# A change to a kernel

A Trainium2 kernel in raw Bass. Each change is traced through the code before it is run; then its result is given, and at the end why.

## The inputs

From the reference program:

~~~python
kernel_name = 'mk_gnn_ffn_d2_gnn_r8_707b2c'
~~~

The reference program's inputs, by name, type and shape:

~~~text
x: float32 [6250, 256]
src: int32 [206250]
dst: int32 [206250]
edge_weight: float32 [206250]
L0_gnn_W: float32 [256, 256]
L0_gnn_att_src: float32 [4, 64]
L0_gnn_att_dst: float32 [4, 64]
L0_gnn_bias: float32 [256]
L0_ffn_Wr: float32 [256, 8]
L0_ffn_br: float32 [8]
L0_ffn_ln_g: float32 [8, 256]
L0_ffn_ln_b: float32 [8, 256]
L0_ffn_W1: float32 [8, 256, 1024]
L0_ffn_b1: float32 [8, 1024]
L0_ffn_W2: float32 [8, 1024, 256]
L0_ffn_b2: float32 [8, 256]
L1_gnn_W1: float32 [256, 256]
L1_gnn_b1: float32 [256]
L1_gnn_W2: float32 [256, 256]
L1_gnn_b2: float32 [256]
L1_ffn_W_gat: float32 [256, 16]
L1_ffn_att_src: float32 [4, 4]
L1_ffn_att_dst: float32 [4, 4]
L1_ffn_b_gat: float32 [16]
L1_ffn_ln_gamma: float32 [16]
L1_ffn_ln_beta: float32 [16]
L1_ffn_W1: float32 [4, 256, 512]
L1_ffn_b1: float32 [4, 512]
L1_ffn_W2: float32 [4, 512, 256]
L1_ffn_b2: float32 [4, 256]
L1_ffn_edge_index: int32 [2, 131072]
~~~

## The kernel

This version passes the check below. Parts that the changes do not touch are left out, as marked.

~~~python
from contextlib import ExitStack
import concourse.bass as bass
from concourse import mybir
F32 = mybir.dt.float32
I32 = mybir.dt.int32
U32 = mybir.dt.uint32
ALU = mybir.AluOpType
ACT = mybir.ActivationFunctionType
AX = mybir.AxisListType
P = 128
N = 6250
D = 256
# ... lines 13 to 17 left out
HEADS = 4
# ... lines 19 to 22 left out
GRP = 8
RINGS = 4
# ... lines 25 to 29 left out
E_FREE = 131072
NTF = E_FREE // P
NTS = NTF + NB - 1
SGF = NTS // GRP
NTT = NTS + NTF
TOP = 2
# ... lines 36 to 73 left out
def at_least(eng, sem, value):
    if not isinstance(value, int) or value > 0:
        eng.wait_ge(sem, value)
# ... lines 77 to 104 left out
def setup(sh, x):
    nc = sh.nc
    sh.X = sh.sb("X", [P, NB, D])
    sh.ident = sh.sb("ident", [P, P])
    sh.iota = sh.sb("iota", [P, P])
    sh.ones = sh.sb("ones", [P, P])
    sh.tri = sh.sb("tri", [P, P])
    sh.valid = sh.sb("valid", [P, NB])
    sh.lane = sh.sb("lane", [P, 1])
    s_x, s_cst, s_pre = sh.sem("x_loaded"), sh.sem("constants"), sh.sem("memsets")
    sh.x_ready = (s_x, 7 * 16)
    with Scope(nc) as sc:
        block = sc.block()
        @block.gpsimd
        def _(pool):
            pool.memset(sh.X[:, NB - 1, :], 0.0).then_inc(s_pre, 1)
            pool.memset(sh.ident[:, :], 0.0).then_inc(s_pre, 1)
            pool.memset(sh.ones[:, :], 1.0).then_inc(s_pre, 1)
            pool.memset(sh.valid[:, :], 1.0).then_inc(s_pre, 1)
            pool.iota(sh.iota[:, :], [[1, P]], base=0, channel_multiplier=0,
                      allow_small_or_imprecise_dtypes=True).then_inc(s_cst, 1)
            pool.iota(sh.lane[:, :], [[0, 1]], base=0, channel_multiplier=1,
# ... lines 127 to 130 left out
            pool.affine_select(out=sh.tri[:, :], in_=sh.ones[:, :], compare_op=ALU.is_gt, fill=0.0,
# ... lines 132 to 142 left out
    def __init__(self, sh, sc, tag, mean_rstd, x_ready=None):
        self.sh, self.out, self.x_ready = sh, mean_rstd, x_ready
# ... lines 145 to 179 left out
def project_nodes(sh, tag, stats, weight, ncols, att=None, table=None, table_cols=0, keep=None, keep_from=0,
# ... lines 181 to 187 left out
    with Scope(nc) as sc:
# ... lines 189 to 286 left out
        def _(a):
            @every_round(a)
            def _(it):
                for u in range(U7):
# ... lines 291 to 296 left out
                    if turned_rows is not None:
                        a.activation(turned_rows[:, bass.ds(i, 1)].rearrange("p a c m -> p (a c) m"), pT[u % 2][:, :, :],
                                     ACT.Copy).then_inc(s["kept_turned"], 1)
                    a.activation(XT[:, u % 2, :, :], pT[u % 2][:, :, :], ACT.Copy).then_inc(s["xt"], 1)
        @block.tensor
        def _(pe):
# ... lines 303 to 313 left out
            def product(it, u):
                i = it * U7 + u
                pe.wait_ge(s["xt"], i + 1)
                for done, used in (("ev", table), ("kept", keep)):
                    if used is not None:
                        at_least(pe, s[done], i - 3 if u >= 4 else it * U7)
                for c in range(KC):
                    m = pe.matmul(pO[u % 4][:, :], XT[:, u % 2, c, :], W[:, c, :], start=(c == 0), stop=(c == KC - 1))
                m.then_inc(s["mm"], 1)
            pe.wait_ge(s["fold"] if att else s["w"], 4 * KC if att else 16)
            @every_round(pe)
            def _(it):
                turn(it, 0)
                for u in range(U7):
                    if u + 1 < U7:
                        turn(it, u + 1)
                    product(it, u)
# ... lines 331 to 333 left out
def plan_steps(sh, first_dst, edges, planned, planned_block, stats):
    nc = sh.nc
    s = {n: sh.sem(f"plan_{n}") for n in ("first", "iota", "op", "start", "sums", "tile", "float", "turned", "out",
# ... lines 337 to 342 left out
    with Scope(nc) as sc:
# ... lines 344 to 373 left out
        def _(pool):
            for out, pattern, mult in ((PI, [[0, 1]], 1), (ROW, [[1, NS]], 0), (COL, [[P, SCH]], 1)):
                pool.iota(out[:, :], pattern, base=0, channel_multiplier=mult,
                          allow_small_or_imprecise_dtypes=True).then_inc(s["iota"], 1)
# ... lines 378 to 384 left out
        def _(v):
# ... lines 386 to 389 left out
            v.wait_ge(s["iota"], 3)
# ... lines 391 to 397 left out
            then(v.tensor_tensor(hit, COL[:, :].unsqueeze(2).broadcast_to([P, SCH, P]),
                                 pJ[:, :].unsqueeze(1).broadcast_to([P, SCH, P]), ALU.is_ge))
# ... lines 400 to 415 left out
                    if a == 0:
                        v.tensor_copy(OSRC[:, cols], out).then_inc(s["out"], 1)
                    elif a == 1:
                        v.scalar_tensor_tensor(OUT[:, 0, cols], BF[:, cols], -float(P), out, ALU.mult,
                                               ALU.add).then_inc(s["out"], 1)
                    else:
                        v.tensor_copy(OUT[:, 1, cols], out).then_inc(s["out"], 1)
        block.scalar(norm.on_scalar)
        @block.tensor
        def _(pe):
            pe.wait_ge(s["start"], 1)
            pe.matmul(pJ[:, :], sh.ones[:, :], DIAG[:, :], start=True, stop=True)
            for q in range(4):
                m = pe.matmul(pB[:, q, 0:HB], sh.ones[:, :], GE[:, q * HB:(q + 1) * HB], start=True, stop=True)
            m.then_inc(s["sums"], 1)
            for bk in range(NBK):
                for a in range(NA):
                    n = bk * NA + a
                    if n >= 2:
                        pe.wait_ge(s["out"], n - 1)
                    if a < 2:
                        pe.wait_ge(s["float"], bk * 2 + a + 1)
                    else:
                        pe.wait_ge(s_got[bk], 16 * NA * (min(SCH, (bk + 1) * BK) - bk * BK))
                    for c in range(bk * BK, min(SCH, bk * BK + BK)):
                        rows = RF[:, a, c, :] if a < 2 else RAW[:, a, c, :].bitcast(F32)
                        m = pe.transpose(pT[n % 2][:, (c - bk * BK) * P:(c - bk * BK + 1) * P], rows, sh.ident[:, :])
                    m.then_inc(s["turned"], 1)
class EdgeSort:
    SWEEP = (NB + 1) // 2
    def __init__(self, sh, layer, src_t, dst_t, slots):
        self.sh, self.src_t, self.dst_t, self.slots = sh, src_t, dst_t, slots
        self.ADDR = layer.sb("sort_ADDR", [P, NTF], I32)
        self.PAIR = layer.sb("sort_PAIR", [P, NTF, 2], I32)
        self.FIRST = layer.sb("sort_FIRST", [P, NB + 1])
        self.s_placed = [sh.lasting_sem(f"sort_placed{j}") for j in range(2)]
        self.next = 0
    def over_x(self, block, n, dt=F32):
        ap = self.sh.X[:, block:block - (-n // D), :].rearrange("p i d -> p (i d)")[:, 0:n]
        return ap if dt == F32 else ap.bitcast(dt)
    def place(self, pool, count=NTF):
        for t in range(self.next, min(NTF, self.next + count)):
            j = t // GRP % 2
            if t >= 2 * GRP and t % GRP == 0:
                pool.wait_ge(self.s_placed[j], t // GRP // 2 * GRP * 16)
            pool.indirect_dma_start(self.slots, bass.IndirectOffsetOnAxis(
                ap=self.ADDR[:, t:t + 1].bitcast(U32), axis=0), self.PAIR[:, t, :], None).then_inc(self.s_placed[j], 16)
        self.next = min(NTF, self.next + count)
def graph_pass(sh, tag, planned, planned_block, table, width, acc, acc_zeroed, gather_done, rounds0, keep=None, gmax=None,
               sort=None, place=0):
    nc = sh.nc
    attend = keep is not None
    ranking = attend and sort is not None
    RND = SG // RINGS
    HG = GRP // 2
    BANKS = 4
    AHEAD = 2
    names = ["loaded", "onehot", "added"]
    if attend:
        names += ["staged", "slots_free", "iota", "part", "copied", "z", "lr", "arg", "p", "pcol", "gp"]
    else:
        names.append("sum")
    if ranking:
        names += ["prep", "rank0", "dist", "eq", "scan", "scan_seen", "rank", "prefix", "base", "addr"]
    s = {n: sh.sem(f"{tag}_{n}") for n in names}
    with Scope(nc) as sc:
        if ranking:
            IDX, REL, BLK = sort.over_x(7, NS, I32), sort.over_x(14, NS), sort.over_x(21, NS, I32)[0:1, :]
            HI, RANK, SCAN = sort.over_x(28, NTF), sort.over_x(44, NTF), sort.over_x(40, NTF)
            EQ = [sort.over_x(32, NTF), sort.over_x(36, NTF)]
            SRC, DST, TI = EQ[0].bitcast(I32), SCAN.bitcast(I32), EQ[1].bitcast(I32)
            KEY = sc.sb(f"{tag}_KEY", [P, NB + 1])
            CNT = sc.sb(f"{tag}_CNT", [P, NB + 1])
            BASE = sc.sb(f"{tag}_BASE", [P, NB + 1])
            TB = sc.sb(f"{tag}_TB", [P, NB + 1], I32)
        else:
            IDX = sc.sb(f"{tag}_IDX", [P, NS], I32)
            REL = sc.sb(f"{tag}_REL", [P, NS])
            BLK = sc.sb(f"{tag}_BLK", [1, NS], I32)
        WT = sc.sb(f"{tag}_WT", [P, NS]) if not attend else None
        STG = sc.sb(f"{tag}_STG", [P, RINGS, GRP], I32) if attend else None
        G = sc.sb(f"{tag}_G", [P, RINGS, GRP, width])
        S = sc.sb(f"{tag}_S", [P, RINGS, GRP, P])
        if attend:
            pM = [sc.ps(f"{tag}_pM{j}", [P, 512]) for j in range(BANKS)]
        else:
            pM = [sc.ps(f"{tag}_pM{j}", [P, HG, width]) for j in range(BANKS)]
        if attend:
            ST = sc.sb(f"{tag}_ST", [P, GRP, P])
            PAIRS = GRP // 2
            Z = sc.sb(f"{tag}_Z", [P, 2, 2, GRP, HEADS])
            L = sc.sb(f"{tag}_L", [P, 2, 2, GRP, HEADS])
            ARG = sc.sb(f"{tag}_ARG", [P, 2, GRP, HEADS])
            pT = sc.ps(f"{tag}_pT", [P, GRP, P])
            pAX = sc.ps(f"{tag}_pA", [P, 512])
            pA = pAX[:, 0:2 * GRP * HEADS].rearrange("p (a u h) -> p a u h", a=2, u=GRP)
            pF = sc.ps(f"{tag}_pF", [P, 512])
            pN = pF[:, 256:256 + P]
            before, totals = pAX[:, 128:128 + NB + 1], pAX[:, 256:256 + NB + 1]
        block = sc.block()
        n_loads = (5 if ranking else 3 if attend else 4) * 16
        def over_groups(eng, step):
            for r in range(RINGS):
                step(0, r)
            with eng.Fori(1, RND - 1) as it:
                for r in range(RINGS):
                    step(it, r)
            for r in range(RINGS):
                step(RND - 1, r)
        def over_groups_sorting(eng, step, between=None, after=None):
            half = 1 + sort.SWEEP
            for r in range(RINGS):
                step(0, r, "prepare")
            with eng.Fori(1, half) as it:
                for r in range(RINGS):
                    step(it, r, "count", (it - 1) * 2 + r // 2)
            if between is not None:
                between()
            with eng.Fori(half, half + sort.SWEEP) as it:
                for r in range(RINGS):
                    step(it, r, "rank", (it - half) * 2 + r // 2)
            if after is not None:
                after()
            for rnd in range(half + sort.SWEEP, RND):
                for r in range(RINGS):
                    step(rnd, r)
        def last(rnd, r):
            return isinstance(rnd, int) and rnd * RINGS + r == SG - 1
        def first(rnd, r):
            return isinstance(rnd, int) and rnd * RINGS + r == 0
        def gathered(eng, rnd, r):
            eng.wait_ge(gather_done[r], (rnd + rounds0 + 1) * 16 * GRP)
        def turned(k):
            return 1 if isinstance(k, int) and k == 0 else k * PAIRS - 1
        def spread_out(k):
            return k * PAIRS + 2
        def summed(k, pair):
            return k * PAIRS + 5 + pair
        def factors(par):
            n = GRP * HEADS
            return pF[:, par * n:(par + 1) * n].rearrange("p (u h) -> p u h", h=HEADS)
        @block.sync
        def _(sp):
            sp.dma_start(IDX[:, :], planned[0]).then_inc(s["loaded"], 16)
            sp.dma_start(REL[:, :], planned[1]).then_inc(s["loaded"], 16)
            sp.dma_start(BLK[:, :], planned_block).then_inc(s["loaded"], 16)
            if ranking:
                sp.dma_start(DST, sort.dst_t).then_inc(s["loaded"], 16)
                sp.dma_start(SRC, sort.src_t).then_inc(s["loaded"], 16)
            if not attend:
                sp.dma_start(WT[:, :], planned[2]).then_inc(s["loaded"], 16)
        @block.gpsimd
        def _(pool):
            pool.wait_ge(s["loaded"], n_loads)
            def stage(rnd, r):
                at_least(pool, gather_done[r], (rnd + rounds0) * 16 * GRP)
                pool.tensor_copy(STG[:, r, :], IDX[:, bass.ds((rnd * RINGS + r) * GRP, GRP)]).then_inc(s["staged"], 1)
            def gathers(rnd, r):
                k = rnd * RINGS + r
                pool.wait_ge(s["staged"], k + 1)
                if not isinstance(k, int) or k >= RINGS:
                    pool.wait_ge(s["part"], summed(k - RINGS, PAIRS - 1))
                pool.sem_inc(s["slots_free"], 1)
                for u in range(GRP):
                    pool.indirect_dma_start(G[:, r, u, :], None, table, bass.IndirectOffsetOnAxis(
                        ap=STG[:, r, u:u + 1].bitcast(U32), axis=0)).then_inc(gather_done[r], 16)
            def step(rnd, r):
                if not last(rnd, r):
                    stage(rnd + (r + 1) // RINGS, (r + 1) % RINGS)
                gathers(rnd, r)
            def step_placing(k):
                r = k % RINGS
                for u in range(GRP):
                    if u % HG == 0:
                        at_least(pool, s["sum"], (k - AHEAD) * 2 + u // HG + 1)
                    pool.indirect_dma_start(G[:, r, u, :], None, table, bass.IndirectOffsetOnAxis(
                        ap=IDX[:, k * GRP + u:k * GRP + u + 1].bitcast(U32), axis=0)).then_inc(gather_done[r], 16)
                if k >= SG - place:
                    sort.place(pool, 1)
            if attend:
                pool.iota(RANK, [[P, NTF]], base=P * NTS, channel_multiplier=1,
                          allow_small_or_imprecise_dtypes=True).then_inc(s["rank0"], 1)
                stage(0, 0)
                over_groups(pool, step)
            else:
                for k in range(SG):
                    step_placing(k)
        @block.vector
        def _(v):
            v.wait_ge(s["loaded"], n_loads)
            v.wait_ge(*acc_zeroed)
            def prepare(r):
                if r == 0:
                    v.tensor_scalar(sort.PAIR[:, :, 0], SRC, N - 1, None, ALU.min).then_inc(s["prep"], 1)
                    v.tensor_scalar(TI, DST, P - 1, None, ALU.bitwise_and).then_inc(s["prep"], 1)
                    v.tensor_copy(KEY[:, :], sh.iota[:, 0:NB + 1]).then_inc(s["prep"], 1)
                elif r == 1:
                    v.wait_ge(s["prep"], 3)
                    v.tensor_copy(sort.PAIR[:, :, 1].bitcast(F32), TI).then_inc(s["prep"], 1)
                    v.memset(KEY[:, NB:NB + 1], -1.0).then_inc(s["prep"], 1)
                elif r == 2:
                    v.wait_ge(s["prep"], 5)
                    v.tensor_scalar(TI, DST, 7, None, ALU.logical_shift_right).then_inc(s["prep"], 1)
                else:
                    v.wait_ge(s["prep"], 6)
                    v.tensor_copy(HI, TI).then_inc(s["prep"], 1)
                    v.sem_inc(s["rank"], 2)
            def bases():
                base = Chain(v, s["base"])
                v.wait_ge(s["prefix"], 1)
                base(v.tensor_scalar(TB[:, :], totals, float(P - 1), None, ALU.add))
                base(v.tensor_scalar(TB[:, :], TB[:, :], 7, None, ALU.logical_shift_right))
                base(v.tensor_copy(CNT[:, :], TB[:, :]))
                base(v.tensor_tensor_scan(BASE[:, :], sh.ones[:, 0:NB + 1], CNT[:, :], 0.0, ALU.mult, ALU.add))
                base(v.tensor_tensor(sort.FIRST[:, :], BASE[:, :], CNT[:, :], ALU.subtract))
                base(v.scalar_tensor_tensor(BASE[:, :], sort.FIRST[:, :], float(P), before, ALU.mult, ALU.add))
                base(v.tensor_scalar(BASE[:, :], BASE[:, :], -1.0, None, ALU.add))
                v.wait_ge(s["rank0"], 1)
            def scan_block(b, j):
                v.wait_ge(s["eq"], b + NB + 2)
                v.wait_ge(s["rank"], b + 2)
                v.tensor_tensor_scan(SCAN, sh.ones[:, 0:1].broadcast_to([P, NTF]), EQ[j], BASE[:, bass.ds(b, 1)],
                                     ALU.mult, ALU.add).then_inc(s["scan"], 1)
            def keep_ranks(b, j):
                v.wait_ge(s["scan"], b + 1)
                v.sem_inc(s["scan_seen"], 1)
                v.copy_predicated(RANK, EQ[j].bitcast(I32), SCAN).then_inc(s["rank"], 1)
            def addresses():
                addr = Chain(v, s["addr"])
                v.wait_ge(s["rank"], NB + 3)
                addr(v.tensor_copy(SCAN.bitcast(I32), RANK))
                addr(v.tensor_scalar(EQ[0].bitcast(I32), SCAN.bitcast(I32), P - 1, None, ALU.bitwise_and))
                addr(v.tensor_scalar(EQ[1].bitcast(I32), SCAN.bitcast(I32), 7, None, ALU.logical_shift_right))
                addr(v.scalar_tensor_tensor(sort.ADDR[:, :], EQ[0].bitcast(I32), float(NTT), EQ[1].bitcast(I32),
                                            ALU.mult, ALU.add))
            regs = [v.alloc_register(f"{tag}_v{u}") for u in range(GRP)]
            def onehots(rnd, r):
                k = rnd * RINGS + r
                if not isinstance(k, int) or k >= RINGS:
                    v.wait_ge(s["part"], summed(k - RINGS, PAIRS - 1))
                v.tensor_tensor(S[:, r], pN.unsqueeze(1).broadcast_to([P, GRP, P]),
                                REL[:, bass.ds(k * GRP, GRP)].unsqueeze(2).broadcast_to([P, GRP, P]),
                                ALU.is_equal).then_inc(s["onehot"], 1)
            def onehot(rnd, r, u):
                k = rnd * RINGS + r
                rel = REL[:, bass.ds(k * GRP + u, 1)]
                if u == 0:
                    at_least(v, s["sum"], (k - RINGS + 1) * 2)
                v.tensor_scalar(S[:, r, u, :], sh.iota[:, :], rel, WT[:, bass.ds(k * GRP + u, 1)],
                                ALU.is_equal, ALU.mult).then_inc(s["onehot"], 1)
            def node_sums(blk):
                return acc[:, bass.ds(blk, 1), :].rearrange("p a d -> p (a d)")
            def add(k, u, blk):
                j = k * GRP + u
                if u % 2 == 0:
                    v.wait_ge(s["part"], summed(k, u // 2))
                at_least(v, s["added"], j)
                v.tensor_tensor(node_sums(blk), pM[u % BANKS][:, 0:width], node_sums(blk), ALU.add).then_inc(s["added"], 1)
            def add_of_half(rnd, r, u, blk):
                k = rnd * RINGS + r
                if u % HG == 0:
                    v.wait_ge(s["sum"], k * 2 + u // HG + 1)
                at_least(v, s["added"], k * GRP + u)
                v.tensor_tensor(node_sums(blk), pM[r % 2 * 2 + u // HG][:, u % HG, :], node_sums(blk),
                                ALU.add).then_inc(s["added"], 1)
            def after(rnd, r, n=1):
                return rnd + (r + n) // RINGS, (r + n) % RINGS
            def exists(rnd, r):
                return not isinstance(rnd, int) or rnd < RND
            def step_attend(rnd, r, phase=None, b=None):
                k = rnd * RINGS + r
                par = r % 2
                after_first = not first(rnd, r)
                ahead = exists(*after(rnd, r, 2))
                if ahead:
                    onehots(*after(rnd, r, 2))
                if after_first:
                    blk = load_registers(v, regs, BLK, (k - 1) * GRP)
                def add_before(*us):
                    if after_first:
                        for u in us:
                            add(k - 1, u, blk[u])
                def product(q):
                    rows = G[:, r, 2 * q:2 * q + 2, 0:D].rearrange("p u (h q) -> p u h q", h=HEADS)
                    fac = factors(par)[:, 2 * q:2 * q + 2, :].unsqueeze(3).broadcast_to([P, 2, HEADS, D // HEADS])
                    v.tensor_tensor(rows, rows, fac, ALU.mult).then_inc(s["gp"], 1)
                if phase == "prepare":
                    prepare(r)
                v.wait_ge(s["part"], spread_out(k))
                gathered(v, rnd, r)
                v.tensor_tensor(Z[:, par, 0], G[:, r, :, D:D + HEADS], pA[:, par], ALU.add).then_inc(s["z"], 1)
                v.tensor_tensor(Z[:, par, 1], gmax[:, :].unsqueeze(1).broadcast_to([P, GRP, HEADS]), pA[:, par],
                                ALU.add).then_inc(s["z"], 1)
                v.wait_ge(s["z"], k * 2 + 2)
                v.scalar_tensor_tensor(L[:, par].rearrange("p a u h -> p (a u h)"), Z[:, par].rearrange("p a u h -> p (a u h)"),
                                       SLOPE, Z[:, par].rearrange("p a u h -> p (a u h)"),
                                       ALU.mult, ALU.max).then_inc(s["lr"], 1)
                add_before(0)
                if ahead:
                    v.wait_ge(s["onehot"], k + 3)
                v.wait_ge(s["lr"], k + 1)
                v.tensor_tensor(ARG[:, par], L[:, par, 0], L[:, par, 1], ALU.subtract).then_inc(s["arg"], 1)
                add_before(1, 2, 3)
                if phase == "rank" and r % 2 == 1:
                    scan_block(b, r // 2)
                v.wait_ge(s["p"], k + 1)
                product(0)
                add_before(4, 5)
                product(1)
                add_before(6, 7)
                product(2)
                product(3)
                if phase == "rank" and r % 2 == 1:
                    keep_ranks(b, r // 2)
            def step_weighted(rnd, r):
                blk = load_registers(v, regs, BLK, (rnd * RINGS + r) * GRP)
                for u in range(GRP):
                    if not last(rnd, r):
                        onehot(*after(rnd, r), u)
                    add_of_half(rnd, r, u, blk[u])
            if attend:
                v.tensor_copy(pN, sh.iota[:, :]).then_inc(s["iota"], 1)
                v.wait_ge(s["iota"], 1)
                onehots(0, 0)
                onehots(0, 1)
                over_groups_sorting(v, step_attend, bases, addresses)
                blk = load_registers(v, regs, BLK, (SG - 1) * GRP)
                for u in range(GRP):
                    add(SG - 1, u, blk[u])
            else:
                for u in range(GRP):
                    onehot(0, 0, u)
                over_groups(v, step_weighted)
            v.wait_ge(s["added"], NS)
        if attend:
            @block.scalar
            def _(a):
                def copy(k):
                    a.wait_ge(s["part"], turned(k))
                    a.activation(ST[:, :, :], pT[:, :, :], ACT.Copy).then_inc(s["copied"], 1)
                def distances(n, b, j):
                    a.activation(EQ[j], HI, ACT.Abs, bias=KEY[:, bass.ds(b, 1)], scale=-1.0).then_inc(s["dist"], 1)
                def equal(n, b, j, count):
                    a.wait_ge(s["dist"], n + 1)
                    a.activation(EQ[j], EQ[j], ACT.Relu, bias=sh.ones[:, 0:1], scale=-1.0,
                                 accum_out=CNT[:, bass.ds(b, 1)] if count else None).then_inc(s["eq"], 1)
                def step(rnd, r, phase=None, b=None):
                    k = rnd * RINGS + r
                    sorting = phase in ("count", "rank") and r % 2 == 0
                    a.wait_ge(s["arg"], k + 1)
                    at_least(a, s["gp"], k * HG)
                    a.activation(factors(r % 2), ARG[:, r % 2], ACT.Exp).then_inc(s["p"], 1)
                    a.activation(G[:, r, :, D:D + HEADS], ARG[:, r % 2], ACT.Exp).then_inc(s["pcol"], 1)
                    if not last(rnd, r):
                        copy(k + 1)
                    if phase == "prepare" and r == RINGS - 1:
                        a.wait_ge(s["prep"], 7)
                    if sorting:
                        n = b if phase == "count" else b + NB + 1
                        if phase == "rank":
                            a.wait_ge(s["rank"], b + 1)
                        distances(n, b, r // 2)
                    if sorting:
                        equal(n, b, r // 2, phase == "count")
                copy(0)
                over_groups_sorting(a, step)
        @block.tensor
        def _(pe):
            regs = [pe.alloc_register(f"{tag}_p{u}") for u in range(GRP)] if attend else None
            def transposes(k, r):
                at_least(pe, s["copied"], k)
                pe.wait_ge(s["onehot"], k + 1)
                for u in range(GRP):
                    m = pe.transpose(pT[:, u, :], S[:, r, u, :], sh.ident[:, :])
                return m
            def spread(k, r):
                blk = load_registers(pe, regs, BLK, k * GRP)
                at_least(pe, s["z"], 2 * k)
                pe.wait_ge(s["copied"], k + 1)
                for u in range(GRP):
                    nodes = keep[:, bass.ds(blk[u], 1), HEADS:2 * HEADS].rearrange("p a h -> p (a h)")
                    m = pe.matmul(pA[:, r % 2, u, :], ST[:, u, :], nodes, start=True, stop=True)
                return m
            def pair_sums(k, r, pair):
                if pair == 0:
                    pe.wait_ge(s["pcol"], k + 1)
                pe.wait_ge(s["gp"], k * PAIRS + pair + 1)
                at_least(pe, s["added"], k * GRP + 2 * pair + 2 - BANKS)
                for u in (2 * pair, 2 * pair + 1):
                    m = pe.matmul(pM[u % BANKS][:, 0:width], S[:, r, u, :], G[:, r, u, :], start=True, stop=True)
                m.then_inc(s["part"], 1)
            def prefix():
                pe.wait_ge(s["eq"], NB + 1)
                pe.matmul(before, sh.tri[:, :], CNT[:, :], start=True, stop=True)
                pe.matmul(totals, sh.ones[:, :], CNT[:, :], start=True, stop=True).then_inc(s["prefix"], 1)
            def step_attend(rnd, r, phase=None, b=None):
                k = rnd * RINGS + r
                if not last(rnd, r):
                    m = transposes(k + 1, (r + 1) % RINGS)
                if first(rnd, r):
                    m.then_inc(s["part"], 2)
                else:
                    pair_sums(k - 1, (r - 1) % RINGS, 2)
                    pair_sums(k - 1, (r - 1) % RINGS, 3)
                pair_sums(k, r, 0)
                if not last(rnd, r):
                    spread(k + 1, (r + 1) % RINGS)
                pair_sums(k, r, 1)
            def step_weighted(rnd, r):
                k = rnd * RINGS + r
                gathered(pe, rnd, r)
                pe.wait_ge(s["onehot"], (k + 1) * GRP)
                for half in range(2):
                    at_least(pe, s["added"], (k - 2) * GRP + (half + 1) * HG)
                    for u in range(half * HG, (half + 1) * HG):
                        m = pe.matmul(pM[r % 2 * 2 + half][:, u % HG, :], S[:, r, u, :], G[:, r, u, :], start=True, stop=True)
                    m.then_inc(s["sum"], 1)
            pe.wait_ge(s["loaded"], n_loads)
            if attend:
                transposes(0, 0).then_inc(s["part"], 1)
                spread(0, 0).then_inc(s["part"], 1)
                over_groups_sorting(pe, step_attend, prefix)
                pair_sums(SG - 1, RINGS - 1, 2)
                pair_sums(SG - 1, RINGS - 1, 3)
            else:
                over_groups(pe, step_weighted)
def table_maximum(sh, tag, keep, col, gmax):
    nc = sh.nc
    s = {n: sh.sem(f"{tag}_{n}") for n in ("max", "turned", "diag", "spread", "done")}
    with Scope(nc) as sc:
        M = sc.sb(f"{tag}_M", [P, HEADS])
        MH = sc.sb(f"{tag}_MH", [HEADS, 1])
        DG = sc.sb(f"{tag}_DG", [HEADS, HEADS])
        pM = sc.ps(f"{tag}_pM", [HEADS, P])
        pG = sc.ps(f"{tag}_pG", [P, HEADS])
        block = sc.block()
        @block.vector
        def _(v):
            v.tensor_reduce(M[:, :], keep[:, 0:NB - 1, col:col + HEADS].rearrange("p i h -> p h i"),
                            AX.X, ALU.max).then_inc(s["max"], 1)
            v.wait_ge(s["max"], 1)
            v.tensor_tensor(M[0:LAST, :], M[0:LAST, :], keep[0:LAST, NB - 1, col:col + HEADS],
                            ALU.max).then_inc(s["max"], 1)
            v.wait_ge(s["turned"], 1)
            v.tensor_reduce(MH[:, :], pM[:, :], AX.X, ALU.max).then_inc(s["diag"], 1)
            v.wait_ge(s["diag"], 1)
# ... lines 862 to 866 left out
        def _(pe):
# ... lines 868 to 870 left out
            pe.matmul(pG[:, :], sh.ones[0:HEADS, :], DG[:, :], start=True, stop=True).then_inc(s["spread"], 1)
def self_factor(sh, v, a, s, keep, col, gmax, Z, PS):
    def on_vector():
        av, dv = keep[:, :, col:col + HEADS], keep[:, :, col + HEADS:col + 2 * HEADS]
        v.tensor_tensor(Z[:, 0], av, dv, ALU.add).then_inc(s, 1)
        v.tensor_tensor(Z[:, 1], gmax[:, :].unsqueeze(1).broadcast_to([P, NB, HEADS]), dv, ALU.add).then_inc(s, 1)
# ... lines 877 to 885 left out
def finish_attention(sh, tag, acc, table, keep, gmax, bias, x, sort, count):
# ... lines 887 to 892 left out
    with Scope(nc) as sc:
# ... lines 894 to 918 left out
        def _(v):
# ... lines 920 to 924 left out
            def spread(ap):
                return ap.unsqueeze(3).broadcast_to([P, U7, HEADS, D // HEADS])
# ... lines 927 to 930 left out
            def stage(it, n):
# ... lines 932 to 942 left out
                elif n == 3:
                    v.tensor_tensor(sums, sums, B[:, :].unsqueeze(1).broadcast_to([P, U7, D]), ALU.add).then_inc(s["op"], 1)
# ... lines 945 to 954 left out
def finish_weighted(sh, tag, acc, stats, w1t, w2t, b1, b2, sort, count):
# ... lines 956 to 958 left out
    with Scope(nc) as sc:
# ... lines 960 to 982 left out
        def _(a):
# ... lines 984 to 990 left out
            def _(it):
                for u in range(U7):
# ... lines 993 to 1000 left out
                    a.activation(XT[:, u % 2], pT[u % 2][:, :, :, :], ACT.Copy).then_inc(s["xt"], 1)
# ... lines 1002 to 1028 left out
        def _(v):
# ... lines 1030 to 1045 left out
            def outputs(it):
# ... lines 1047 to 1049 left out
                v.tensor_tensor(O[:, :, :], pall, B[:, 0, :].unsqueeze(1).broadcast_to([P, U7, D]), ALU.add).then_inc(s["op"], 1)
# ... lines 1051 to 1070 left out
class DenseExperts:
    E, H = 4, 512
    HC = H // P
    def __init__(self, sh, layer, tag, w1, b1, w2, b2, ys):
        self.sh, self.src, self.ys = sh, (w1, b1, w2, b2), ys
        E, HC = self.E, self.HC
# ... lines 1077 to 1130 left out
def load_slots(sh, tag, sort, slot, offset_of, keep, ad_at, dense):
    s = {n: sh.sem(f"{tag}_{n}") for n in ("row", "op", "ge", "sums", "done", "loaded")}
    C = NTS // 4
    E = dense.E
    with Scope(sh.nc) as sc:
# ... lines 1136 to 1144 left out
        def _(pool):
            pool.iota(ROW[:, :], [[1, NTS]], base=0, channel_multiplier=0,
# ... lines 1147 to 1149 left out
        def _(sp):
            for sem in sort.s_placed:
                sp.wait_ge(sem, NTF // 2 * 16)
# ... lines 1153 to 1172 left out
        def _(pe):
# ... lines 1174 to 1178 left out
            for q in range(4):
                m = pe.matmul(pB[:, q, 0:C], sh.ones[0:NB, :], GE[:, q * C:(q + 1) * C], start=True, stop=True)
            m.then_inc(s["sums"], 1)
def slot_pass(sh, tag, sort, slot, offset_of, table, ad_at, gmax, pS_all, dense, slot_rows, gather_done, rounds0):
# ... lines 1183 to 1188 left out
    E = dense.E
    PAIRS = [[0], [1, 2], [3], [4, 5], [6], [7, 8], [9], [10, 11]]
    REST = [[0], [1], [2], [3], [], []]
    NPAIR = sum(len(x) for x in PAIRS)
    CH = -(-NTS // P)
    s = {n: sh.sem(f"{tag}_{n}") for n in ("iota", "onehot", "sum", "turned", "ad", "z", "lr", "arg", "p", "pcol", "gp",
                                           "zeroed", "slots_turned", "slots_copied", "slots_stored")}
    s_rows = [sh.sem(f"{tag}_rows{r}") for r in range(RINGS)]
    with Scope(nc) as sc:
        G = sc.sb(f"{tag}_G", [P, RINGS, GRP, width])
        S = sc.sb(f"{tag}_S", [P, RINGS, GRP, P])
# ... lines 1200 to 1208 left out
        pF = sc.ps(f"{tag}_pF", [P, 2, GRP, HEADS])
# ... lines 1210 to 1232 left out
        def pairs(it, g):
            if not exists(it, g):
                return []
            table_of = REST if isinstance(it, int) and it == FULL else PAIRS
# ... lines 1237 to 1244 left out
        def _(sp):
# ... lines 1246 to 1255 left out
            def step(it, g):
                for pair in pairs(*later(it, g, -2)):
                    dense.store(sp, *block_expert(*pair))
# ... lines 1259 to 1266 left out
        def _(pool):
            node_of_slot = slot[:, :, :].rearrange("p t c -> p (t c)")
            for k in range(SGF):
                r = k % RINGS
                at_least(pool, s["sum"], k - RINGS + 1)
                for u in range(GRP):
                    pool.indirect_dma_start(G[:, r, u, :], None, table, bass.IndirectOffsetOnAxis(
                        ap=node_of_slot[:, 2 * (k * GRP + u):2 * (k * GRP + u) + 1].bitcast(U32), axis=0)).then_inc(gather_done[r], 16)
        @block.vector
        def _(v):
            v.tensor_copy(pN[:, :], sh.iota[:, :]).then_inc(s["iota"], 1)
# ... lines 1278 to 1287 left out
            v.wait_ge(s["iota"], 1)
            def onehots(it, g):
                k, r = number(it, g), g % RINGS
                at_least(v, s["sum"], k - RINGS + 1)
                v.tensor_tensor(S[:, r], pN[:, :].unsqueeze(1).broadcast_to([P, GRP, P]),
                                slot[:, bass.ds(k * GRP, GRP), 1].bitcast(F32).unsqueeze(2).broadcast_to([P, GRP, P]),
# ... lines 1294 to 1298 left out
            def step(it, g):
# ... lines 1300 to 1302 left out
                v.tensor_tensor(Z[:, par, 0], G[:, r, :, HE:width], pA[:, par], ALU.add).then_inc(s["z"], 1)
                v.tensor_tensor(Z[:, par, 1], gmax[:, :].unsqueeze(1).broadcast_to([P, GRP, HEADS]), pA[:, par],
                                ALU.add).then_inc(s["z"], 1)
                v.wait_ge(s["z"], k * 2 + 2)
                v.scalar_tensor_tensor(L[:, par].rearrange("p a u h -> p (a u h)"), Z[:, par].rearrange("p a u h -> p (a u h)"),
                                       SLOPE, Z[:, par].rearrange("p a u h -> p (a u h)"),
                                       ALU.mult, ALU.max).then_inc(s["lr"], 1)
                v.wait_ge(s["lr"], k + 1)
                v.tensor_tensor(ARG[:, par], L[:, par, 0], L[:, par, 1], ALU.subtract).then_inc(s["arg"], 1)
# ... lines 1312 to 1315 left out
                for pair in pairs(*later(it, g, -2)):
                    dense.add_b2(v, *block_expert(*pair))
                v.wait_ge(s["p"], k + 1)
                rows = G[:, r, :, 0:HE].rearrange("p u (h q) -> p u h q", h=HEADS)
                v.tensor_tensor(rows, rows, pF[:, par].unsqueeze(3).broadcast_to([P, GRP, HEADS, EX]),
                                ALU.mult).then_inc(s["gp"], 1)
# ... lines 1322 to 1326 left out
        def _(a):
            def step(it, g):
                k, r = number(it, g), g % RINGS
                a.wait_ge(s["arg"], k + 1)
                at_least(a, s["gp"], k)
                a.activation(pF[:, g % 2], ARG[:, g % 2], ACT.Exp).then_inc(s["p"], 1)
                a.activation(G[:, r, :, HE:width], ARG[:, g % 2], ACT.Exp).then_inc(s["pcol"], 1)
                for pair in pairs(it, g):
                    dense.gelu(a, *block_expert(*pair))
            over_groups(a, step)
        @block.tensor
        def _(pe):
# ... lines 1339 to 1351 left out
            def sums(it, g):
# ... lines 1353 to 1355 left out
                pe.wait_ge(s["pcol"], k + 1)
                pe.wait_ge(s["gp"], k + 1)
                for u in range(GRP):
                    m = pe.matmul(pS_all[:, bass.ds(at[u], width)], S[:, r, u, :], G[:, r, u, :], start=False, stop=False,
                                  skip_group_check=True)
                m.then_inc(s["sum"], 1)
            def step(it, g):
                if exists(*later(it, g, 1)):
                    spread(*later(it, g, 1))
                for pair in pairs(it, g):
                    dense.by_w1(pe, *block_expert(*pair))
                    if not (isinstance(it, int) and it == 0 and pair[1] == 0):
                        dense.by_w2(pe, *block_expert(*pair_before(*pair)))
# ... lines 1369 to 1382 left out
def score_and_mix(sh, tag, pS_all, keep, gmax, b_gat, gamma, beta, ys, out):
# ... lines 1384 to 1389 left out
    with Scope(nc) as sc:
        ZS = sc.sb(f"{tag}_ZS", [P, 2, NB, HEADS])
        PS = sc.sb(f"{tag}_PS", [P, NB, HEADS])
        R = sc.sb(f"{tag}_R", [P, NB, HE])
# ... lines 1394 to 1429 left out
        def _(v):
# ... lines 1431 to 1435 left out
            def all16(j):
                return PAR[:, j, :].unsqueeze(1).broadcast_to([P, NB, HE])
            def per_head(ap):
                return ap.unsqueeze(3).broadcast_to([P, NB, HEADS, EX])
# ... lines 1440 to 1453 left out
            then(v.tensor_tensor(R[:, :, :], R[:, :, :], MU[:, :].unsqueeze(2).broadcast_to(wide), ALU.subtract))
# ... lines 1455 to 1459 left out
            then(v.tensor_tensor(R[:, :, :], R[:, :, :], VR[:, :].unsqueeze(2).broadcast_to(wide), ALU.mult))
# ... lines 1461 to 1465 left out
            def by_e(ap):
                return ap.unsqueeze(1).broadcast_to(all_e)
            def by_i(ap):
                return ap.unsqueeze(2).broadcast_to(all_e)
            then(v.tensor_scalar(REV[:, :], sh.iota[:, 0:EX], -1.0, float(EX), ALU.mult, ALU.add))
# ... lines 1471 to 1504 left out
def route(sh, tag, E, logits, weights, pos, pos_get, expert_of, sort=None, count=0):
# ... lines 1506 to 1508 left out
    s = {n: sh.sem(f"{tag}_{n}") for n in ("iota", "op", "diff", "onehots", "exp", "mm")}
    with Scope(nc) as sc:
# ... lines 1511 to 1523 left out
        BASE = sc.sb(f"{tag}_BASE", [P, E])
# ... lines 1525 to 1530 left out
        def _(pool):
            pool.iota(DUMP[:, :], [[P, TOP]], base=ROWS, channel_multiplier=1,
                      allow_small_or_imprecise_dtypes=True).then_inc(s["iota"], 1)
# ... lines 1534 to 1540 left out
        def _(pe):
            pe.wait_ge(s["onehots"], 1)
            for k in range(TOP):
                rhs = OH[:, k].rearrange("p i e -> p (i e)")
                pe.matmul(pW[:, k, 0:NB * E], sh.tri[:, :], rhs, start=True, stop=True)
                m = pe.matmul(pC[:, k, 0:NB * E], sh.ones[:, :], rhs, start=True, stop=True)
            m.then_inc(s["mm"], 1)
        @block.vector
        def _(v):
            then = Chain(v, s["op"])
            all_e = [P, NB, E]
            def by_e(ap):
                return ap.unsqueeze(1).broadcast_to(all_e)
            def by_i(ap):
                return ap.unsqueeze(2).broadcast_to(all_e)
            then(v.tensor_scalar(REV[:, :], sh.iota[:, 0:E], -1.0, float(E), ALU.mult, ALU.add))
# ... lines 1557 to 1578 left out
            for e in range(E):
                then(v.tensor_tensor_scan(INC[:, :, e], sh.ones[:, 0:J], TOT[:, :, e], 0.0, ALU.mult, ALU.add))
# ... lines 1581 to 1583 left out
            then(v.tensor_tensor_scan(CUM[:, :], sh.ones[:, 0:E], TF[:, :], 0.0, ALU.mult, ALU.add))
            then(v.tensor_tensor(BASE[:, :], CUM[:, :], TF[:, :], ALU.subtract))
            then(v.tensor_scalar(BASE[:, :], BASE[:, :], float(P), None, ALU.mult))
# ... lines 1587 to 1589 left out
            then(v.tensor_tensor(INC[:, :, :], INC[:, :, :], BASE[:, :].unsqueeze(1).broadcast_to([P, J, E]), ALU.add))
            then(v.tensor_tensor(INC[:, :, :], INC[:, :, :], OH[:, :, :, :].rearrange("p k i e -> p (k i) e"), ALU.mult))
            then(v.tensor_reduce(PF[:, :], INC[:, :, :], AX.X, ALU.add))
            v.wait_ge(s["iota"], 1)
# ... lines 1594 to 1598 left out
            then(v.tensor_scalar(EF[:, :], sh.iota[0:1, 0:NT], CUM[0:1, 0:1], None, ALU.is_ge))
            for e in range(1, E - 1):
                then(v.scalar_tensor_tensor(EF[:, :], sh.iota[0:1, 0:NT], CUM[0:1, e:e + 1], EF[:, :], ALU.is_ge, ALU.add))
            then(v.tensor_copy(expert_of[:, 0:NT], EF[:, :]))
def order_rows(sh, tag, E, stats, stats2, pos, node_of, rows, ew, sort=None, count=0):
# ... lines 1604 to 1609 left out
    with Scope(nc) as sc:
# ... lines 1611 to 1613 left out
        HI = sc.sb(f"{tag}_HI", [P, TOP, NB])
        SCALE = sc.sb(f"{tag}_SCALE", [P, NB])
# ... lines 1616 to 1623 left out
        def _(pool):
            pool.iota(NODE[:, :], [[P, NB]], base=0, channel_multiplier=1,
# ... lines 1626 to 1636 left out
        def _(a):
            a.wait_ge(s["affine"], 2 if stats2 is None else 5)
            for i in range(NB):
                if i >= XB:
                    a.wait_ge(s_row[i % XB], i // XB * 16)
                a.activation(XR[:, i % XB, :], sh.X[:, i, :], ACT.Identity, bias=SHIFT[:, i:i + 1],
                             scale=SCALE[:, i:i + 1]).then_inc(s["xn"], 1)
        @block.vector
        def _(v):
# ... lines 1646 to 1665 left out
            def _(it):
                for k in range(TOP):
                    for u in range(U7):
                        n, i = it * COLS + k * U7 + u, it * U7 + u
                        at_least(v, s["mm"], n - U7 + 1)
                        v.tensor_scalar(OL[:, u, :], sh.iota[:, :], LO[:, k, bass.ds(i, 1)], None,
                                        ALU.is_equal).then_inc(s["lo"], 1)
                        v.tensor_scalar(MV[:, u, :], sh.iota[:, 0:NT], HI[:, k, bass.ds(i, 1)], NODE[:, bass.ds(i, 1)],
# ... lines 1674 to 1688 left out
class ExpertWeights:
    def __init__(self, sh, layer, tag, E, H, w1, b1, w2, b2, ln_g=None, ln_b=None):
        self.sh, self.tag, self.E, self.H, self.src = sh, tag, E, H, (w1, w2, b2)
# ... lines 1692 to 1699 left out
        self.turned, self.copied = (sh.sem(f"{tag}_{n}") for n in ("turned", "copied"))
# ... lines 1701 to 1716 left out
    def on_vector(self, v):
        v.wait_ge(self.turned, 1)
        for j, (_, m) in enumerate(self.vecs):
            v.tensor_copy(self.VT[:, j, 0:m], self.pV[:, j, 0:m]).then_inc(self.copied, 1)
def experts(sh, tag, E, H, ew, expert_of, node_of, rows, ys, y_stored, sort=None, count=0):
# ... lines 1722 to 1728 left out
    s = {n: sh.sem(f"{tag}_{n}") for n in ("staged", "slot_free", "tin", "xt", "h", "gelu", "y", "yc")}
    s_x = [sh.lasting_sem(f"{tag}_x{j}") for j in range(2)]
    s_w1 = [sh.lasting_sem(f"{tag}_w1_{j}") for j in range(SLOTS)]
    with Scope(nc) as sc:
# ... lines 1733 to 1774 left out
        def _(pool):
            def fetch(rnd, j):
                t, b = rnd * SLOTS + j, j % 2
                at_least(pool, s_x[b], (rnd * (SLOTS // 2) + j // 2) * 16)
                pool.tensor_copy(STG[:, b:b + 1], node_of[:, bass.ds(t, 1)]).then_inc(s["staged"], 1)
                at_least(pool, s["tin"], t - 1)
                pool.wait_ge(s["staged"], t + 1)
# ... lines 1782 to 1791 left out
        def _(a):
            regs = [a.alloc_register(f"{tag}_a{j}") for j in range(2)]
            def copy_in(t, b, e):
                a.wait_ge(s["tin"], t + 1)
                at_least(a, s["h"], (t - 1) * HC)
                if not ew.gain:
                    a.activation(XT[:, b], pI[:, :, :], ACT.Copy).then_inc(s["xt"], 1)
                    return
                for c in range(KC):
                    col = bass.ds(e * KC + c, 1)
                    m = a.activation(XT[:, b, c, :], pI[:, c, :], ACT.Identity, bias=VT[:, 2, col], scale=VT[:, 1, col])
                m.then_inc(s["xt"], 1)
            a.wait_ge(ew.copied, len(ew.vecs))
# ... lines 1805 to 1871 left out
def combine(sh, tag, weights, pos_get, ys, y_stored, y_counts, out=None, then=None):
    nc = sh.nc
    s = {n: sh.sem(f"{tag}_{n}") for n in ("staged", "sum", "set_free")}
    s_got = [sh.lasting_sem(f"{tag}_got{j}") for j in range(2)]
    PAIRS = U7 * TOP
    with Scope(nc) as sc:
        R = sc.sb(f"{tag}_R", [P, 2, TOP, U7, D])
# ... lines 1879 to 1903 left out
        if out is not None:
            s_o = sh.sem("out_stored")
            @block.sync
            def _(sp):
                for it in range(NB // U7):
                    sp.wait_ge(s["sum"], (it + 1) * PAIRS)
# ... lines 1910 to 1915 left out
        def _(pool):
            for sem, count in zip(y_stored, y_counts):
                pool.wait_ge(sem, count)
            def step(rnd, par):
                it = rnd * 2 + par
                at_least(pool, s_got[par], rnd * PAIRS * 16)
                pool.tensor_copy(STG[:, par], pos_get[:, :, bass.ds(it * U7, U7)]).then_inc(s["staged"], 1)
                at_least(pool, s["sum"], (it - 1) * PAIRS)
                pool.wait_ge(s["staged"], it + 1)
# ... lines 1925 to 1931 left out
        def _(v):
            def normalise(it, par):
                at_least(v, t["ag"], it * U7)
                v.wait_ge(s["sum"], (it + 1) * PAIRS)
# ... lines 1936 to 1955 left out
            def step(rnd, par):
                it = rnd * 2 + par
                v.wait_ge(s_got[par], (rnd + 1) * PAIRS * 16)
                for k in range(TOP):
                    for u in range(U7):
                        if k > 0:
                            v.wait_ge(s["sum"], it * PAIRS + u + 1)
# ... lines 1963 to 1974 left out
def add_bias(sh, tag, L, bias, E):
    s_b, s_a = sh.sem(f"{tag}_loaded"), sh.sem(f"{tag}_added")
    with Scope(sh.nc) as sc:
# ... lines 1978 to 1983 left out
        def _(v):
            v.wait_ge(s_b, 16)
            v.tensor_tensor(L[:, :, :], L[:, :, :], B[:, :].unsqueeze(1).broadcast_to([P, NB, E]), ALU.add).then_inc(s_a, 1)
# ... lines 1987 to 1999 left out
def build(nc, a, out):
    def dram(name, shape):
        return nc.dram_tensor(name, shape, F32, kind="Internal").ap()
    with ExitStack() as ctx:
        sh = Shared(nc, ctx)
# ... lines 2005 to 2035 left out
        with Scope(nc) as layer:
# ... lines 2037 to 2044 left out
            with Scope(nc) as inner:
                stats2 = inner.sb("stats2", [P, NB, 2])
                with Scope(nc) as router:
                    logits = router.sb("logits0", [P, NB, 8])
                    project_nodes(sh, "p1", stats, a["L0_ffn_Wr"], 8, keep=logits, stats2=stats2, sort=sort, count=55, fetch=ew.fetch)
# ... lines 2050 to 2104 left out
def kernel(**inputs):
# ... lines 2106 to 2116 left out
    arrays["fsrc_t"] = edge_columns(fe[0], NTF, 0)
    arrays["fdst_t"] = edge_columns(fe[1], NTF, 0)
# ... lines 2119 to 2125 left out
~~~

## The check

Each version is built for the chip and then run in the instruction-level simulator with its race detector on. The run must end, and the outputs must be finite and agree with the reference within bounds. A version can fail by a data race, a semaphore race, a deadlock, NaN or inf, wrong values, a read of memory that it has not written, or a refusal by the build. The simulator fills memory that was never written with NaN and refuses most reads of bytes that still belong to an earlier tile.

## Change 1, to the kernel above

~~~diff
--- before.py
+++ after.py
@@ -511,6 +511,7 @@
             pA = pAX[:, 0:2 * GRP * HEADS].rearrange("p (a u h) -> p a u h", a=2, u=GRP)
             pF = sc.ps(f"{tag}_pF", [P, 512])
             pN = pF[:, 256:256 + P]
+            p1 = pF[:, 384:385]
             before, totals = pAX[:, 128:128 + NB + 1], pAX[:, 256:256 + NB + 1]
         block = sc.block()
         n_loads = (5 if ranking else 3 if attend else 4) * 16
@@ -634,7 +635,7 @@
             def scan_block(b, j):
                 v.wait_ge(s["eq"], b + NB + 2)
                 v.wait_ge(s["rank"], b + 2)
-                v.tensor_tensor_scan(SCAN, sh.ones[:, 0:1].broadcast_to([P, NTF]), EQ[j], BASE[:, bass.ds(b, 1)],
+                v.tensor_tensor_scan(SCAN, p1.broadcast_to([P, NTF]), EQ[j], BASE[:, bass.ds(b, 1)],
                                      ALU.mult, ALU.add).then_inc(s["scan"], 1)
             def keep_ranks(b, j):
                 v.wait_ge(s["scan"], b + 1)
@@ -735,7 +736,8 @@
                     add_of_half(rnd, r, u, blk[u])
             if attend:
                 v.tensor_copy(pN, sh.iota[:, :]).then_inc(s["iota"], 1)
-                v.wait_ge(s["iota"], 1)
+                v.tensor_copy(p1, sh.ones[:, 0:1]).then_inc(s["iota"], 1)
+                v.wait_ge(s["iota"], 2)
                 onehots(0, 0)
                 onehots(0, 1)
                 over_groups_sorting(v, step_attend, bases, addresses)
~~~

### Trace

1. The diff, hunk by hunk.
 - Setup: `p1 = pF[:, 384:385]` names one fp32 column of PSUM tile `pF` ([P, 512], one 2 KiB bank). It sits beside `pN` (256:384) and `factors` (0:64).
 - `scan_block`: the first input of `tensor_tensor_scan` moves from `sh.ones[:, 0:1]` (SBUF) to `p1` (PSUM), broadcast to [P, NTF].
 - Start of the vector stream: one more `tensor_copy` fills `p1`, `s["iota"]` gets a second increment, and the wait rises from 1 to 2.

2. Columns. `factors(par)` takes par*32 to par*32+32, so 0:64. `pN` ends at 384 and `p1` starts there. `before` and `totals` live in `pAX`, another tile. No bytes overlap, and the 512-column tile holds column 384. No space is added.

3. Is `p1` written before it is read? `v.tensor_copy(p1, sh.ones[:, 0:1]).then_inc(s["iota"], 1)` is followed by `v.wait_ge(s["iota"], 2)` on the same engine. The two increments sum to 2, so the wait means both copies are complete. The first scan comes at round `half` = 1 + 25 = 26 (NB = 49 from N = 6250, SWEEP = 25). No matmul targets `pF`, so no later write changes column 384. Closed by that wait. In this pass the printed streams increment `iota` nowhere else, so the count is unambiguous.

4. Operand legality. The copy writes fp32 to PSUM, a 4-byte dtype at an aligned address. The scan has `p1` in PSUM and `EQ[j]` in SBUF, with `BASE` as a pointer scalar, so it has one PSUM tensor input; the Trainium skill's PSUM page permits VectorE at most one. The step-0 broadcast resembles the shape used before. The value is still 1.0, so the arithmetic stays the same.

5. Who else touches the `pF` bank? ScalarE does: `a.activation(factors(r % 2), ARG[:, r % 2], ACT.Exp).then_inc(s["p"], 1)` writes all 128 partitions. VectorE reads it in `product` and `onehots`. The PSUM page says that two different engines on one bank and quadrant collide even at disjoint columns. Each VectorE access therefore needs ordering against each Exp.

6. The existing accesses first. `onehots(*after(rnd, r, 2))` reads `pN` at the head of step k. Before ARG is computed, `v.wait_ge(s["onehot"], k + 3)` holds, since groups 0 to k+2 have been issued. Exp(k) waits for `arg` >= k+1, so it follows that read. `product(0)` waits for `p` >= k+1, so it follows Exp(k). Exp(k+1) waits for `gp` >= (k+1)*4, so it follows all four products. VectorE thus stays off `pF` between issuing `arg` k+1 and passing `p` k+1.

7. Where does the scan fall? In step k the order is: ARG with `then_inc(s["arg"], 1)`; `add_before(1, 2, 3)`; `scan_block(b, r // 2)` when the phase is "rank" and r is odd; then `v.wait_ge(s["p"], k + 1)`. That puts it inside the window of step 6. The old scan read only SBUF there; the new one streams 1024 elements from the `pF` bank.

8. Could the scan's own waits order it after Exp(k)? Take rnd = 26, r = 1: k = 105, b = 0, j = 0.
 - `v.wait_ge(s["eq"], b + NB + 2)` waits for 51. Counting supplies 50 `eq` increments (b = 0..49), and the 51st comes from ScalarE at k = 104, r = 0. That instruction is issued before Exp(105), so it does not cover Exp(105).
 - `v.wait_ge(s["rank"], b + 2)` waits for 2, which VectorE supplied through `sem_inc(s["rank"], 2)` in `prepare(3)`.
 - The adds wait on `part` for group 104 and on `added`. The PE products of group 104 need `pcol` >= 105 and `gp` of group 104, both from step 104, not Exp(105).
 Nothing makes the scan wait for Exp(105).

9. Could Exp(105) wait for the scan? It waits for `arg` >= 106, issued before the scan, and `gp` >= 420, reached by the products of step 104. Neither includes `scan`. Exp(105) writes columns 32:64 of the bank and may run together with the scan's read of column 384, with no ordering in either direction.

10. Other trips. k = 107 (r = 3, b = 1) has the same shape: `eq` >= 52 comes from step 106, and Exp(107) is released by `arg` >= 108. At rnd = 50, r = 3 (b = 49) the same holds. The count phase runs no scan, so it is clean. `keep_ranks` comes after the `p` wait and touches SBUF only. The added startup copy precedes any `arg`, so it cannot meet an Exp.

11. Could the three adds delay the scan past Exp in practice? They might, but duration is not an ordering, and ScalarE can be late with preceding work on its own queue. The missing edge is present in all 50 scans. No deadlock arises, as the wait conditions are otherwise unchanged, and the values would be right without a collision. The forecast is a PSUM bank conflict between ScalarE's Exp into `factors` and VectorE's scan reading `p1`, first met in round 26, r = 1.

Verdict before the run: it fails with a data race (chance of passing: 6 in 100).

### Result

The version failed with a data race.

~~~text
PsumBankConflict: PSUM bank conflict (core 0): DVE READ(g0_pF) and the earlier Activation WRITE(g0_pF) both use PSUM bank 7, partitions 0-31, and nothing orders them: the earlier instruction is Activation instruction #469 and engine DVE is only synchronized with Activation instructions through #468.
Prior Instruction I-4167 : ACT Activation wait:S[g0_gp]>=R[Activation_tmp_4141] out=[dt.float32@g0_pF_set+32:[[512, 128], [1, 32]]] in=[dt.float32@g0_ARG_set+32:[[64, 128], [1, 32]], 0, 1, 0] func=ActivationFunctionType.Exp  update:S[g0_p]++1
Current Instruction I-3131 : DVE TensorScalarPtr out=[dt.float32@X_set+10240:[[12544, 128], [1, 1024]]] in=[dt.float32@g0_pF_set+384:[[512, 128], [0, 1024]], dt.float32@g0_BASE_set:R[DVE_tmp_3134][[50, 128], [1, 1]], dt.float32@X_set+8192:[[12544, 128], [1, 1024]]] op0=AluOpType.mult reverse0=False op1=AluOpType.add reverse1=False apply_transpose=False is_tensor_scalar_addr=False is_scalar_tensor_tensor=True is_tensor_tensor_scan=True negate_second_output=False  update:S[g0_scan]++1
~~~

## Trying a fix

Trace steps 7 to 9 found this: I-3131, the scan reading `g0_pF` column 384, is unordered against Exp I-4167 writing columns 32:64. Instruction #469 is that Exp; DVE knows only #468. The scan needs `p` before it and its own completion before the last `gp`.

~~~diff
--- before.py
+++ after.py
@@ -718,7 +718,7 @@
                 v.tensor_tensor(ARG[:, par], L[:, par, 0], L[:, par, 1], ALU.subtract).then_inc(s["arg"], 1)
                 add_before(1, 2, 3)
+                v.wait_ge(s["p"], k + 1)
                 if phase == "rank" and r % 2 == 1:
                     scan_block(b, r // 2)
-                v.wait_ge(s["p"], k + 1)
                 product(0)
                 add_before(4, 5)
@@ -726,7 +726,7 @@
                 add_before(6, 7)
                 product(2)
-                product(3)
                 if phase == "rank" and r % 2 == 1:
                     keep_ranks(b, r // 2)
+                product(3)
             def step_weighted(rnd, r):
                 blk = load_registers(v, regs, BLK, (rnd * RINGS + r) * GRP)
~~~

`p` >= k+1 puts the scan after Exp(k). `keep_ranks` waits for `scan` before `product(3)`, whose `gp` increment Exp(k+1) needs, so the scan's completion is covered too. Counts stay the same. The needed `eq` is issued in step k-1, before Exp(k), so no cycle appears, and the `rank` increment comes only earlier in program order. The remaining risk is a different conflict hidden behind this one, which looks small. Chance of passing: 90 in 100.

The patched version passed the check.

The run confirms that the two moves together give an order the checker accepts; it was not run on a chip. The patch cures the fault and keeps `p1` in PSUM. It gives up the freedom of the scan to overlap Exp(k), and holds `product(3)` behind the scan's completion. No run tested either hunk alone. By the code, the first hunk is the cure, and the scan did not need its completion before the last `gp`: in the old order `keep_ranks` already waits for `scan` at the end of step k, before ARG of step k+1 raises `arg` to k+2, and Exp(k+1) waits for that count. The second hunk adds an order that this fault does not require. Another place, not run, is before ARG, with a wait on `scan` ahead of the `arg` increment.

## Why change 1 failed

The deciding rule is in the Trainium skill's PSUM page: two engines on one bank and quadrant conflict even at disjoint columns. Before the change the scan read only SBUF, so its place between the `arg` increment and the `p` wait did no harm. By that page a chip would be harmed whenever the two overlap: `PSUM_COLLISION`, status 1004, and mostly wrong data for the reader. No chip run is shown.

The trace in hindsight. The forecast was right, and steps 7 to 9 decided it. Recounted: `half` = 26, k = 105, `eq` >= 51 after 50 counting increments, `gp` >= 420 = 105 * 4, and 50 scans all hold. Step 8 leaves out that the add for u = 2 also follows `spread(105)`, which waits for `copied` >= 106; that copy is issued in ScalarE's step 104, so it too stops short of Exp(105). The other 49 scans were not reached by the report; in the patched version, which passed, the moved `p` wait puts each after its Exp(k), and the wait on `scan` in `keep_ranks`, together with the next `arg`, puts each before Exp(k+1).

To carry over. When an operand moves from SBUF into a PSUM tile that another engine writes, check every new read against that engine's accesses to the whole bank and quadrant, not just to the same columns, and place it relative to the handshake waits that keep the two engines apart.
